# A change to a kernel

A Trainium2 kernel in raw Bass. Each change is traced through the code before it is run; then its result is given, and at the end why.

## The inputs

The reference program's inputs, by name, type and shape:

~~~text
x: float32 [4, 512, 512]
ctx_2048: float32 [4, 512, 512]
g_xattn: float32 [2]
g_ffn: float32 [2]
L0_xattn_w: float32 [512]
L0_xattn_u: float32 [512]
L0_ffn_w1: float32 [2048, 512]
L0_ffn_w2: float32 [2048, 512]
L0_ffn_w3: float32 [512, 2048]
L1_xattn_wq: float32 [512, 512]
L1_xattn_bq: float32 [512]
L1_xattn_wkv: float32 [1024, 512]
L1_xattn_bkv: float32 [1024]
L1_xattn_wp: float32 [512, 512]
L1_xattn_bp: float32 [512]
L1_ffn_gamma: float32 [512]
L1_ffn_W: float32 [512, 512]
~~~

## The kernel

This version passes the check below. Parts that the changes do not touch are left out, as marked.

~~~python
from contextlib import ExitStack
import concourse.bass as bass
# ... lines 3 to 8 stand in the diff
P = 128
BATCH, SEQ, D = 4, 512, 512
TOK = BATCH * SEQ // P
TB = SEQ // P
DB = D // P
FF = 2048
FB = FF // P
# ... lines 16 to 18 left out
HEADS, DH = 16, 32
HG = P // DH
SCALE = DH ** -0.5
RND = 12582912.0
XUP = 1024.0
WUP = 256.0
LN_EPS = 1e-5
def up_to(eng, sem, value):
    if isinstance(value, int) and value <= 0:
        return
    eng.wait_ge(sem, value)
class Chain:
    def __init__(self, eng, sem):
        self.eng, self.sem, self.base, self.n = eng, sem, 0, 0
    def link(self, ins):
        ins.then_inc(self.sem, 1)
        self.n += 1
        self.eng.wait_ge(self.sem, self.base + self.n)
    def turn(self, per_turn, k):
        self.before, self.per_turn = self.base + self.n, per_turn
        self.base, self.n = self.before + per_turn * k, 0
    def turns_over(self, turns):
        assert self.n == self.per_turn, (self.n, self.per_turn)
        self.base, self.n = self.before + turns * self.per_turn, 0
def flamingo_kernel(nc, x, ctx_2048, g_xattn, g_ffn, w, u, w1, w2, w3, wq, bq, wkv, bkv, wp, bp, gamma, wl, out):
    stack = ExitStack()
    with stack:
        def sb(name, shape, dt):
            return stack.enter_context(nc.sbuf_tensor(name, shape, dt))
        def sem(name):
            return stack.enter_context(nc.semaphore(name))
        x_rows = x.rearrange("b (t p) d -> p (b t) d", p=P)
        out_rows = out.rearrange("b (t p) d -> p (b t) d", p=P)
        ctx_rows = ctx_2048.rearrange("b (t p) d -> b p t d", p=P)
# ... lines 53 to 58 left out
        X = sb("X", [P, TOK, D], F32)
        WQT = sb("WQT", [P, DB, D], F16)
        WPT = sb("WPT", [P, DB, D], F16)
        WLT = sb("WLT", [P, DB, D], F16)
        id32 = sb("id32", [P, P], F32)
        id16 = sb("id16", [P, P], F16)
        ones = sb("ones", [P, P], F32)
        bv_all = sb("bv_all", [P, D], F32)
        bp_all = sb("bp_all", [P, D], F32)
        gam_all = sb("gam_all", [P, D], F32)
        swp_all = sb("swp_all", [P, D], F32)
        vec = sb("vec", [P, 64], F32)
# ... lines 71 to 92 stand in the diff
        W3T = A[:, 16384:24576].rearrange("p (k c) -> p k c", k=FB)
        wkv_raw = A[:, 0:8192].bitcast(F32)
        wkv_hi, wkv_lo = A[:, 8192:12288], A[:, 12288:16384]
# ... lines 96 to 100 left out
        def part(count, dt, pat=None, **kw):
            n16 = count * (2 if dt == F32 else 1)
            a = B[:, used[0]:used[0] + n16]
            used[0] += n16
            assert used[0] <= NB, used[0]
            if dt == F32:
                a = a.bitcast(F32)
            return a.rearrange(pat, **kw) if pat else a
        WKVH = part(DB * 2 * D, F16, "p (k c) -> p k c", k=DB)
        WKVL = part(DB * 2 * D, F16, "p (k c) -> p k c", k=DB)
        CTX = part(TB * D, F32, "p (t d) -> p t d", t=TB)
        XN = part(TB * D, F32, "p (t d) -> p t d", t=TB)
        VT = part(DB * SEQ, F32, "p (k s) -> p k s", k=DB)
        CH = part(DB * SEQ, F16, "p (k s) -> p k s", k=DB)
        CL = part(DB * SEQ, F16, "p (k s) -> p k s", k=DB)
# ... lines 116 to 125 stand in the diff
        VO = [part(512, F32) for _ in range(2)]
        ints = [XN[:, 0:2, :].rearrange("p t d -> p (t d)").bitcast(F16).rearrange("p (k d) -> p k d", k=DB),
                XN[:, 2:4, :].rearrange("p t d -> p (t d)").bitcast(F16).rearrange("p (k d) -> p k d", k=DB),
                CH]
        wl_raw = VT
# ... lines 131 to 141 left out
        at = used[0]
        KS = A[:, 0:8192].rearrange("p (h s) -> p h s", h=HEADS)
        QS = A[:, 8192:16384].rearrange("p (h s) -> p h s", h=HEADS)
        PR = [A[:, 16384 + 1024 * n:16384 + 1024 * (n + 1)].bitcast(F32) for n in range(8)]
        QALL = part(2 * DB * TOK * P, F16, "p (h k s) -> p h k s", h=2, k=DB)
        LX, LI = part(D, F32), part(D, F16)
        LT = part(D, F16, "p (k t) -> p k t", k=DB)
        SXB, DIAG = part(P, F32), part(P, F32)
        QF, QB = part(D, F32, "p (k t) -> p k t", k=DB), part(D, F32, "p (k t) -> p k t", k=DB)
        QM, QSC, QR = part(4, F32), part(4, F32), part(4, F32)
        VB = part(TB * D, F32, "p (t d) -> p t d", t=TB)
        NMX = part(16, F32, "p (t j) -> p t j", t=TB)
        NHL = part(32, F16, "p (t h j) -> p t h j", t=TB, h=2)
        CT = part(512, F16)
        OT, SM = part(512, F32), part(512, F32)
        RDEN = part(16, F32)
        sc3 = part(64, F32, "p (n t) -> p n t", t=TB)
        FV, FR, ZM, ZAM, ZR, ZSC = (sc3[:, n, 0:2] for n in range(6))
        OM, OSC, OR, OST = (part(TOK, F32) for _ in range(4))
# ... lines 161 to 168 left out
        Z = part(2 * D, F32, "p (t d) -> p t d", t=2)
        ZI = part(2 * D, F16, "p (t d) -> p t d", t=2)
        ZT = part(2 * D, F16, "p (n t) -> p n t", t=P)
        k_dram = nc.dram_tensor("k_parts", (BATCH, 2, D, SEQ), F16, kind="Internal").ap()
# ... lines 173 to 178 stand in the diff
        piece_in = [sem("piece_in0"), sem("piece_in1")]
        dve_step, act_step, pool_step = sem("dve_step"), sem("act_step"), sem("pool_step")
        vec_ps = sem("vec_ps")
        vec_dve, vec_act = sem("vec_dve"), sem("vec_act")
        stats_ready, rstd_ready = sem("stats_ready"), sem("rstd_ready")
        wkv_hi_done, wkv_lo_done, ints_done = sem("wkv_hi_done"), sem("wkv_lo_done"), sem("ints_done")
# ... lines 185 to 194 stand in the diff
        st2, rstd2, xhl = sem("st2"), sem("rstd2"), sem("xhl")
        pxn_done, xt_done, xu_done, lx_done = sem("pxn_done"), sem("xt_done"), sem("xu_done"), sem("lx_done")
# ... lines 197 to 231 left out
        def batches(eng, turn_):
            turn_(0, True, False)
            with eng.Fori(1, BATCH - 1) as b:
                turn_(b, False, False)
            turn_(BATCH - 1, False, True)
        def there(u):
            return not isinstance(u, int) or u >= 0
        def following(b, g):
            return (b, g + 1) if g < DB - 1 else (b + 1, 0)
        def x_turned(eng, k, a):
            eng.wait_ge(xT_in[a], (k + 1) * 16)
        def preceding(b, g):
            return (b, g - 1) if g else (b - 1, DB - 1)
        block = stack.enter_context(nc.Block())
        @block.sync
        def _(sp):
            for to, frm in ((vrows[0:4, :], by_block(w)), (vrows[4:8, :], by_block(u)), (vrows[8:12, :], by_block(bq)),
# ... lines 249 to 252 left out
                sp.dma_start(to, frm).then_inc(small_in, 16)
            sp.dma_start(wkv_raw.rearrange("p (k d) -> p k d", d=D), tiled(wkv)).then_inc(wkv_in, 16)
            sp.dma_start(X[:, 0:TB, :], x_rows[:, 0:TB, :]).then_inc(x_in[0], 16)
            sp.dma_start(CTX, ctx_rows[0]).then_inc(ctx_in, 16)
            sp.dma_start(wq_raw, tiled(wq)).then_inc(wqp_in, 16)
            sp.dma_start(wp_raw, tiled(wp)).then_inc(wqp_in, 16)
# ... lines 259 to 298 stand in the diff
            def turn_x(i, a):
                sp.wait_ge(xhi, i + 1)
# ... lines 301 to 351 left out
            def store(s, live):
                if live(s - LAG):
                    u = s - LAG
                    sp.wait_ge(z_added, u + 1)
                    sp.dma_start(out_rows[:, bass.ds(u * 2, 2), :], X[:, bass.ds(u * 2, 2), :]).then_inc(out_done, 16)
# ... lines 357 to 359 left out
        def _(pool):
            step = Chain(pool, pool_step)
            for t in (id32, id16):
                step.link(nc.gpsimd.memset(t[:, :], 0.0))
                nc.gpsimd.affine_select(out=t[:, :], in_=t[:, :], compare_op=ALU.not_equal, fill=1.0, base=0,
                                        pattern=[[-1, P]], channel_multiplier=1).then_inc(consts_set, 1)
            nc.gpsimd.memset(ones[:, :], 1.0).then_inc(consts_set, 1)
            nc.gpsimd.memset(eps[:, 0:4], LN_EPS)
# ... lines 368 to 382 stand in the diff
                pool.wait_ge(ctx_hi, s + 1)
                pool.wait_ge(ctx_vt, s + 1)
# ... lines 385 to 412 stand in the diff
                        up_to(pool, k_out[k % 2], 16 * (2 * b + k // 2))
                    else:
# ... lines 415 to 429 stand in the diff
                step.link(nc.gpsimd.tensor_tensor(rs1[:, 0:1], mv1[:, 0, 1:2], eps[:, 0:1], ALU.add))
                step.link(nc.gpsimd.tensor_tensor(rs1[:, 0:1], rs1[:, 0:1], half[:, 0:1], ALU.pow))
                step.link(nc.gpsimd.tensor_tensor(nm1[:, 0:1], mv1[:, 0, 0:1], rs1[:, 0:1], ALU.mult))
                nc.gpsimd.tensor_tensor(sh1[:, 0:1], held[:, 1:2], nm1[:, 0:1], ALU.subtract).then_inc(rstd2, 1)
            def prep_lo(i):
                pool.wait_ge(xhl, i + 1)
                pool.wait_ge(xhi, i + 1)
                nc.gpsimd.tensor_tensor(PHL[:, 1, :], PD, PHL[:, 0, :], ALU.subtract).then_inc(xlo, 1)
            def lo_part(i, j):
# ... lines 439 to 442 left out
                nc.gpsimd.tensor_tensor(HLb[j][:, 1, :], Db[j % 2], HLb[j][:, 0, :], ALU.subtract).then_inc(lo_done, 1)
            def q_rstd(u):
# ... lines 445 to 448 left out
                nc.gpsimd.tensor_tensor(sh1[:, 1:2], held[:, 1:2], nm1[:, 1:2], ALU.subtract).then_inc(rstd3, 1)
# ... lines 450 to 453 left out
            def x_bias(u):
                pool.wait_ge(qs3, u + 1)
                rows = X[:, bass.ds(u, 1), :].rearrange("p a d -> p (a d)")
                nc.gpsimd.tensor_tensor(rows, rows, bp_all[:, :], ALU.add).then_inc(x_biased, 1)
            def q_low(u):
                pool.wait_ge(q_hi, u + 1)
                nc.gpsimd.tensor_tensor(held[:, 0:1], held[:, 1:2], held[:, 1:2], ALU.add)
                cols = bass.ds(u * P, P)
# ... lines 462 to 504 left out
            def add_weights(b, first, last):
                for g in range(DB):
                    n = b * DB + g
                    for t in (1, 2):
                        for j in range(HG):
# ... lines 510 to 514 left out
                            nc.gpsimd.tensor_tensor(ACC[j], PR[j] if t == 1 else ACC[j], PR[(HG * t + j) % 8],
                                                    ALU.add).then_inc(acc_done, 1)
            batches(pool, add_weights)
            def out_step(s, live):
# ... lines 519 to 521 left out
                if live(s - 1):
# ... lines 523 to 528 left out
                    rows = X[:, bass.ds(u * 2, 2), :]
                    nc.gpsimd.tensor_tensor(rows, rows, RO, ALU.add).then_inc(x3_ready, 1)
            pipeline(pool, out_step)
        @block.scalar
        def _(act):
            step = Chain(act, act_step)
# ... lines 535 to 542 stand in the diff
                act.wait_ge(small_turned, g + 1)
                nc.scalar.copy(turned_rows(g), bank_rows(g)).then_inc(small_out_act, 1)
            act.wait_ge(swp_ps, 1)
            nc.scalar.copy(swp_all[:, :], bank[7][:, :]).then_inc(small_out_act, 1)
            act.wait_ge(vec_act, 2)
            act.wait_ge(consts_set, 4)
            def high_context(b):
                for k in range(DB):
                    act.wait_ge(vT_ps, b * DB + k + 1)
                    if k == 0:
# ... lines 553 to 596 stand in the diff
                                         scale=1.0 / WUP).then_inc(key_f, 1)
                    act.wait_ge(key_f, s + 1)
                    if isinstance(b, int):
                        up_to(act, k_out[k % 2], 16 * (2 * b + k // 2))
# ... lines 601 to 608 stand in the diff
                    for n in range(3):
                        ins = nc.scalar.activation(JUNK, wst[k % 2][:, n, :], ACT.Abs,
                                                   accum_out=absw[:, n, bass.ds(s, 1)])
                        if n < 2:
                            step.link(ins)
# ... lines 614 to 629 stand in the diff
                act.wait_ge(rstd2, i + 1)
                up_to(act, xt_done, i)
                nc.scalar.activation(PXN, row(i), ACT.Identity, bias=sh1[:, 0:1], scale=rs1[:, 0:1]).then_inc(pxn_done, 1)
            def prep_round(i):
                act.wait_ge(xt_done, i + 1)
                nc.scalar.activation(PT, PT, ACT.Copy, bias=RND).then_inc(xu_done, 1)
            def prep_hi(i):
                act.wait_ge(xhl, i + 1)
                nc.scalar.copy(PHL[:, 0, :], PD).then_inc(xhi, 1)
            def silu(c, q):
                act.wait_ge(a_ps, c + 1)
                up_to(act, h_done, c - 1)
                nc.scalar.activation(SAb[q], bank[q][:, :], ACT.Silu, scale=SA).then_inc(silu_done, 1)
            def round_up(c, q):
                act.wait_ge(t_done, c + 1)
                nc.scalar.activation(Tb[q], Tb[q], ACT.Copy, bias=RND).then_inc(u_done, 1)
            def high(i, j):
                act.wait_ge(d_done, FC * i + j + 1)
                up_to(act, hT_in[j], i * 16)
                nc.scalar.copy(HLb[j][:, 0, :], Db[j % 2]).then_inc(hi_done, 1)
# ... lines 650 to 662 left out
            def q_bias(u):
                act.wait_ge(qf_ready, u + 1)
                up_to(act, q_lo, u)
                for k in range(DB):
                    last_ = nc.scalar.activation(QB[:, k, :], QF[:, k, :], ACT.Identity, bias=BQ[:, k:k + 1],
                                                 scale=SWQP[:, k:k + 1])
# ... lines 669 to 712 left out
            q_norm(TOK - 1)
            q_bias(TOK - 2)
# ... lines 715 to 720 stand in the diff
                act.wait_ge(c_ps, n + 1)
                up_to(act, c_in, n * 32)
                nc.scalar.copy(CT[0:8, :], bank16[4][0:8, 0:512]).then_inc(ct_ready, 1)
            def ot_out(b, g):
# ... lines 725 to 727 left out
                nc.scalar.copy(OT, bank[6][:, :]).then_inc(ot_ready, 1)
            def attend(b, first, last):
                for g in range(DB):
                    n = b * DB + g
                    for t in range(TB):
# ... lines 733 to 735 left out
                        for j in range(HG):
# ... lines 737 to 743 left out
                            nc.scalar.activation(PR[(HG * t + j) % 8], bank[2 + j % 2][:, :], ACT.Exp,
                                                 scale=SCALE).then_inc(exp_done, 1)
# ... lines 746 to 748 left out
            def out_step(s, live):
# ... lines 750 to 754 left out
                if live(s - 1):
                    act.wait_ge(w_ps, s)
                    up_to(act, x3_ready, s - 1)
                    for t in range(2):
                        last = nc.scalar.activation(RO[:, t, :], bank[t][:, :], ACT.Copy,
                                                    scale=OST[:, bass.ds((s - 1) * 2 + t, 1)])
# ... lines 761 to 777 left out
        def _(pe):
            mm, turn = nc.tensor.matmul, nc.tensor.transpose
# ... lines 780 to 782 left out
            for g, (src, _, n) in enumerate(T_GROUPS):
# ... lines 784 to 789 left out
                if g >= 4:
                    pe.wait_ge(small_out_act if g % 2 == 0 else small_out_dve, (g - 4) // 2 + 1)
                if g == 12:
                    pass
                rows = src.rearrange("p (t k d) -> p t k d", k=DB, d=P)
# ... lines 795 to 799 left out
                if g == 7:
                    pe.wait_ge(wl_sum, 1)
                    pe.wait_ge(vec_dve, 1)
                    mm(bank[6][:, 0:1], ones[:, :], PART[:, 3:4], start=True, stop=True).then_inc(wl_mean_ps, 1)
            pe.wait_ge(swp_diag, 1)
            mm(bank[7][:, :], ones[:, :], T32[:, 2, :], start=True, stop=True).then_inc(swp_ps, 1)
            pe.wait_ge(small_out_act, 8)
            pe.wait_ge(small_out_dve, 7)
            def key_turn(b, k):
# ... lines 809 to 817 stand in the diff
                    pe.wait_ge(ctx_in, 16 * (b + 1))
                else:
                    pe.wait_ge(ctx_in, (b + 1) * 16)
                for k in range(DB):
# ... lines 822 to 827 stand in the diff
            def y_turn(s):
# ... lines 829 to 835 stand in the diff
            def mix(b, first, last):
                for k in range(DB):
                    s = b * DB + k
                    if not (last and k == DB - 1):
# ... lines 840 to 845 stand in the diff
                    for p, j in parts:
                        if k == 0 and p == 2 and j == 0:
                            pe.wait_ge(ctx_lo, DB * b + DB)
                        wt, cx = operands[p]
                        last_ = mm(bank[6][:, :], wt[:, j, k * P:k * P + P], cx[:, j, :],
                                   start=(p == 0 and j == 0), stop=(p == 2 and j == DB - 1))
                    last_.then_inc(key_ps, 1)
                    if k > 0:
                        y_turn(s - 1)
                    up_to(pe, val_sb, s)
                    for p, j in parts:
                        wt, cx = operands[p]
                        last_ = mm(bank[7][:, :], cx[:, j, k * P:k * P + P], wt[:, j, D:2 * D],
                                   start=(p == 0 and j == 0), stop=(p == 2 and j == DB - 1))
# ... lines 860 to 874 stand in the diff
            pe.wait_ge(means_in, 1)
            mm(bank[7][:, 0:3], ones[:, :], PART[:, 0:3], start=True, stop=True).then_inc(means_ps, 1)
# ... lines 877 to 905 left out
            def q_project(u):
                pe.wait_ge(lt_out, u + 1)
                up_to(pe, qf_ready, u)
                for k in range(DB):
                    for j in range(DB):
                        last_ = mm(bank[7][:, k * P:k * P + P], WQT[:, j, k * P:k * P + P], LT[:, j, :],
# ... lines 912 to 939 left out
            def rows(b, g, n):
# ... lines 941 to 947 left out
            def c_turn(b, g):
# ... lines 949 to 951 left out
                for t in range(TB):
                    last_ = turn(bank16[4][0:8, t * P:t * P + P], NHL[:, t, :, :].rearrange("p h j -> p (h j)"), id16[:, :])
# ... lines 954 to 961 left out
            def weigh(b, g, t):
# ... lines 963 to 966 left out
                for j in range(HG):
                    last_ = mm(bank[6][DH * j:DH * j + DH, :], VB[:, t, (HG * g + j) * DH:(HG * g + j + 1) * DH],
# ... lines 969 to 979 left out
            def o_turn(b, g):
# ... lines 981 to 983 left out
                for t in range(TB):
                    last_ = turn(bank[5][:, t * P:t * P + P], OT[:, t * P:t * P + P], id32[:, :])
                last_.then_inc(o_ps, 1)
            def sum_turn(b, g, final=False):
# ... lines 988 to 990 left out
                for t in range(TB):
                    last_ = turn(bank[4][:, t * P:t * P + P], SM[:, t * P:t * P + P], id32[:, :])
# ... lines 993 to 1035 left out
            def turn_pair(to, src, done):
                for t in range(2):
                    for k in range(DB):
                        last_ = turn(to[:, (DB * t + k) * P:(DB * t + k + 1) * P], src[:, t, k * P:k * P + P], id16[:, :])
                last_.then_inc(done, 1)
            def project(first_bank, src, wt, done):
                for t in range(2):
                    for k in range(DB):
                        last_ = mm(bank[first_bank + t][:, :], src[:, DB * t + k, :], wt[:, k, :],
# ... lines 1045 to 1066 left out
        def _(dve):
            step = Chain(dve, dve_step)
            link = step.link
            ts, tt, stt = nc.vector.tensor_scalar, nc.vector.tensor_tensor, nc.vector.scalar_tensor_tensor
            reduce, recip = nc.vector.tensor_reduce, nc.vector.reciprocal
            dve.wait_ge(small_in, 16 * NSMALL)
            dve.wait_ge(vec_ps, 1)
            link(nc.vector.tensor_copy(vec[:, 0:16], bank[6][:, 0:16]))
            link(ts(NWP, W_, 0.0, -1.0, ALU.max, ALU.mult))
# ... lines 1076 to 1082 stand in the diff
            stt(wkv_lo, wkv_raw, WUP, wkv_hi, ALU.mult, ALU.subtract).then_inc(wkv_lo_done, 1)
            for b in range(1):
                dve.wait_ge(x_in[b], 16)
                for t in range(TB):
                    last = nc.vector.bn_stats(st[:, TB * b + t, :], X[:, TB * b + t, :])
# ... lines 1088 to 1091 left out
            def small_out(g):
                dve.wait_ge(small_turned, g + 1)
                nc.vector.tensor_copy(turned_rows(g), bank_rows(g)).then_inc(small_out_dve, 1)
# ... lines 1095 to 1114 left out
            ts(ints[2], wl_raw, 1.0, None, ALU.min).then_inc(ints_done, 1)
            dve.wait_ge(consts_set, 4)
# ... lines 1117 to 1120 left out
            for b in range(1, BATCH):
# ... lines 1122 to 1125 left out
                for t in range(TB):
                    last = nc.vector.bn_aggr(mv[:, TB * b + t, :], st[:, TB * b + t, :])
                last.then_inc(stats_ready, 1)
            small_out(9)
            small_out(11)
# ... lines 1131 to 1176 stand in the diff
            reduce(PART[:, 0:3], absw[:, :, :], AX.X, ALU.add).then_inc(means_in, 1)
            dve.wait_ge(means_ps, 1)
            link(ts(MEAN[:, 0:3], bank[7][:, 0:3], 1.0 / (FF * D), 1e-30, ALU.mult, ALU.max))
            link(tt(C3, MEAN[:, 0:1], MEAN[:, 1:2], ALU.mult))
            link(ts(TMPS, C3, 8.0, None, ALU.mult))
# ... lines 1182 to 1185 left out
            link(ts(TMPS, MEAN[:, 0:1], 8.0 * XUP, None, ALU.mult))
            link(recip(C2, TMPS))
            link(ts(SA, MEAN[:, 0:1], 1.0 / XUP, None, ALU.mult))
            dve.wait_ge(mixed, 4 * BATCH)
            dve.wait_ge(key_lo, 4 * BATCH)
# ... lines 1191 to 1197 stand in the diff
            grouped = lambda a: a.rearrange("p (g e) -> p g e", g=NG)
            spread = lambda n: gsm[:, n, :].rearrange("p (g e) -> p g e", e=1).to_broadcast([P, NG, GS])
            def prep_stats(i):
                nc.vector.memset(held[:, 3:4], 0.0)
                link(nc.vector.bn_stats(st1[:, 0, :], X[:, bass.ds(i, 1), :].rearrange("p a d -> p (a d)")))
                nc.vector.memset(held[:, 2:3], 0.0)
                nc.vector.bn_aggr(mv1[:, 0, :], st1[:, 0, :]).then_inc(st2, 1)
            def prep_max(i):
# ... lines 1206 to 1210 left out
                tt(grouped(PT), grouped(PXN), spread(6), ALU.mult).then_inc(xt_done, 1)
            def prep_scaled(i):
                dve.wait_ge(xu_done, i + 1)
                up_to(dve, xlo, i)
                stt(grouped(PD), grouped(PT), RND, spread(7), ALU.subtract, ALU.mult).then_inc(xhl, 1)
            def hidden(c, q):
                dve.wait_ge(b_ps, c + 1)
                dve.wait_ge(silu_done, c + 1)
                stt(Hb[q], bank[2 + q][:, :], C2, SAb[q], ALU.mult, ALU.mult).then_inc(h_done, 1)
# ... lines 1220 to 1228 left out
            def residual(i, q):
# ... lines 1230 to 1233 left out
                rows = X[:, bass.ds(i, 1), :].rearrange("p a d -> p (a d)")
# ... lines 1235 to 1452 left out
~~~

## The check

Each version is built for the chip and then run in the instruction-level simulator with its race detector on. The run must end, and the outputs must be finite and agree with the reference within bounds. A version can fail by a data race, a semaphore race, a deadlock, NaN or inf, wrong values, a read of memory that it has not written, or a refusal by the build. The simulator fills memory that was never written with NaN and refuses most reads of bytes that still belong to an earlier tile. The race detector takes semaphore waits and drains, with what follows from them, as order. Queue order serves between TensorE's matmuls and transposes, except in the row-tile case below; on another engine it does not order a compute instruction's write after an earlier compute instruction's read, whatever the distance. It also counts as data races, when nothing orders them, two engines on one PSUM bank and 32-partition quadrant, reads included; two matmuls from different row tiles of one tiling mode into one bank and quadrant; and two Pool instructions in which different Q7 cores both read or both write the same 16 partitions, the cores being counted from each operand's start partition. A wait on an engine's compute instruction covers its earlier compute instructions. Most reads of SBUF or PSUM bytes last written under another tensor's name are refused, padding included.

## Change 1, to the kernel above

~~~diff
--- before.py
+++ after.py
@@ -3,6 +3,7 @@
 from concourse import mybir
 F32 = mybir.dt.float32
 F16 = mybir.dt.float16
+BF16 = mybir.dt.bfloat16
 ALU = mybir.AluOpType
 ACT = mybir.ActivationFunctionType
 AX = mybir.AxisListType
@@ -71,22 +72,22 @@
         W_, U_, BQ, BK = vec[:, 0:4], vec[:, 4:8], vec[:, 8:12], vec[:, 12:16]
         TG = vec[:, 16:20]
         NWP, UP = vec[:, 20:24], vec[:, 24:28]
-        DEC, US, UM = vec[:, 28:32], vec[:, 32:36], vec[:, 36:40]
+        DEC, US, LUM = vec[:, 28:32], vec[:, 32:36], vec[:, 36:40]
         ABSM, SWQP, RWQP = vec[:, 40:48], vec[:, 48:56], vec[:, 56:64]
         vrows = sb("vrows", [4 * DB, P], F32)
         ffs = sb("ffs", [P, 16], F32)
         PART, MEAN = ffs[:, 0:4], ffs[:, 4:8]
-        SA, C2, EPSH, C3, WS, LSC, TMPS = (ffs[:, n:n + 1] for n in range(8, 15))
+        SA, C2, EPSH, C3, WS, LSC, TMPS, NTG = (ffs[:, n:n + 1] for n in range(8, 16))
         absw = sb("absw", [P, 3, TOK], F32)
         st = sb("st", [P, TOK, 6], F32)
         mv = sb("mv", [P, TOK, 2], F32)
         rs = sb("rs", [P, TOK], F32)
-        shift = sb("shift", [P, TOK], F32)
         eps = sb("eps", [P, 8], F32)
         held = sb("held", [P, 4], F32)
         st1, mv1, rs1 = sb("st1", [P, TB, 6], F32), sb("mv1", [P, TB, 2], F32), sb("rs1", [P, TB], F32)
         sh1, nm1 = sb("sh1", [P, TB], F32), sb("nm1", [P, TB], F32)
         half = sb("half", [P, TOK], F32)
+        WG, WREST = sb("WG", [DB, 3, P], BF16), sb("WREST", [DB, P], F32)
         A = sb("A", [P, 24576], F16)
         W1T = A[:, 0:8192].rearrange("p (k f) -> p k f", k=DB)
         W2T = A[:, 8192:16384].rearrange("p (k f) -> p k f", k=DB)
@@ -116,10 +117,9 @@
         wst = [part(3 * 512, F32, "p (w d) -> p w d", w=3) for _ in range(2)]
         wsg = part(3 * 512, F16, "p (w d) -> p w d", w=3)
         T32 = part(10 * 512, F32, "p (n s) -> p n s", n=10)
-        E = [T32[:, 0, :], T32[:, 1, :]]
-        ER, FT, EV, SUMW, SUMV, IOTA, UE0, UEV = (T32[:, n, :] for n in range(2, 10))
-        UE = [UE0, part(512, F32)]
-        YT = part(512, F32)
+        UE, UEV = [T32[:, 0, :], T32[:, 1, :]], [T32[:, 2, :], T32[:, 3, :]]
+        YT, INV, IOTA = T32[:, 4, :], T32[:, 5, :], T32[:, 7, :]
+        GROW = T32[0:DB, 8:10, :].bitcast(F16).rearrange("p n (h s) -> p (n h) s", h=2)
         JUNK = part(512, F32)
         KF = part(512, F32)
         KHL = [part(2 * 512, F16, "p (h s) -> p h s", h=2) for _ in range(2)]
@@ -173,6 +173,7 @@
         v_dram = nc.dram_tensor("v_rows", (BATCH, SEQ, D), F32, kind="Internal").ap()
         bank = [stack.enter_context(nc.psum_tensor(f"bank{n}", [P, 512], F32)) for n in range(8)]
         bank16 = [t[:, :].bitcast(F16) for t in bank]
+        NUM, DEN, E = bank[3], bank[4], bank[5]
         consts_set, small_in, wkv_in, wqp_in, wl_in = sem("consts_set"), sem("small_in"), sem("wkv_in"), sem("wqp_in"), sem("wl_in")
         x_in = [sem(f"x_in{b}") for b in range(BATCH)]
         ctx_in = sem("ctx_in")
@@ -185,10 +186,12 @@
         wl_sum, wl_mean_ps, swp_diag, swp_ps = sem("wl_sum"), sem("wl_mean_ps"), sem("swp_diag"), sem("swp_ps")
         small_turned, small_out_act, small_out_dve = sem("small_turned"), sem("small_out_act"), sem("small_out_dve")
         vT_ps, ctx_hi, ctx_vt, ctx_lo = sem("vT_ps"), sem("ctx_hi"), sem("ctx_vt"), sem("ctx_lo")
-        xn_ready, kT_ps, exp_k, exp_f, e_ready = sem("xn_ready"), sem("kT_ps"), sem("exp_k"), sem("exp_f"), sem("e_ready")
+        xn_ready, kT_ps, e_ready, grow_set, grow_w = sem("xn_ready"), sem("kT_ps"), sem("e_ready"), sem("grow_set"), sem("grow_w")
         ev_ready, ue_ready, uev_ready, scans_done = sem("ev_ready"), sem("ue_ready"), sem("uev_ready"), sem("scans_done")
-        ratio_ready, y_ready, yT_ps, mixed = sem("ratio_ready"), sem("y_ready"), sem("yT_ps"), sem("mixed")
-        signs, abs_done, wT_ps, wT_out = sem("signs"), sem("abs_done"), sem("wT_ps"), sem("wT_out")
+        sums_done, den_set, num_set = sem("sums_done"), sem("den_set"), sem("num_set")
+        logs_done, inv_ready, trial_done, first_done = sem("logs_done"), sem("inv_ready"), sem("trial_done"), sem("first_done")
+        y_ready, yT_ps, mixed = sem("y_ready"), sem("yT_ps"), sem("mixed")
+        signs, abs_done, wT_in = sem("signs"), sem("abs_done"), sem("wT_in")
         key_ps, key_f, key_hi, key_lo, val_ps, val_sb = sem("key_ps"), sem("key_f"), sem("key_hi"), sem("key_lo"), sem("val_ps"), sem("val_sb")
         k_out, v_out = [sem("k_out0"), sem("k_out1")], [sem("v_out0"), sem("v_out1")]
         means_in, means_ps, ff_scales = sem("means_in"), sem("means_ps"), sem("ff_scales")
@@ -259,40 +262,36 @@
             sp.dma_start(wl_raw, tiled(wl)).then_inc(wl_in, 16)
             for b in range(1, BATCH):
                 sp.dma_start(X[:, TB * b:TB * b + TB, :], x_rows[:, TB * b:TB * b + TB, :]).then_inc(x_in[b], 16)
-            def pieces(b, k):
-                s = b * DB + k
-                if isinstance(s, int):
-                    up_to(sp, signs, s - 1)
-                    up_to(sp, abs_done, s - 1)
-                else:
-                    sp.wait_ge(signs, s - 1)
-                    sp.wait_ge(abs_done, s - 1)
-                dst = wst[k % 2]
+            def pieces(s):
+                up_to(sp, signs, s - 1)
+                up_to(sp, abs_done, s - 1)
+                b, k = divmod(s, DB)
                 for n, frm in enumerate((w1_rows[s], w2_rows[s], w3_rows[b][:, k * 512:k * 512 + 512])):
-                    sp.dma_start(dst[:, n, :], frm).then_inc(piece_in[k % 2], 16)
-            def stores(b, k):
-                s = b * DB + k
-                up_to(sp, key_hi, s + 1)
-                up_to(sp, key_lo, s + 1)
+                    sp.dma_start(wst[k % 2][:, n, :], frm).then_inc(piece_in[k % 2], 16)
+            def turn_weights(s):
+                sp.wait_ge(signs, s + 1)
+                b, k = divmod(s, DB)
+                for n, to in enumerate((W1T[:, :, s * P:s * P + P], W2T[:, :, s * P:s * P + P],
+                                        W3T[:, DB * k:DB * k + DB, b * P:b * P + P])):
+                    sp.dma_start_transpose(to, wsg[:, n, :]).then_inc(wT_in, 16)
+            def stores(s):
+                b, k = divmod(s, DB)
+                sp.wait_ge(key_hi, s + 1)
+                sp.wait_ge(key_lo, s + 1)
                 sp.dma_start(k_dram[b].rearrange("h (k p) s -> k p h s", p=P)[k], KHL[k % 2]).then_inc(k_out[k % 2], 16)
-                up_to(sp, val_sb, s + 1)
+                sp.wait_ge(val_sb, s + 1)
                 sp.dma_start(v_dram[b].rearrange("(t p) d -> t p d", p=P)[k], VO[k % 2]).then_inc(v_out[k % 2], 16)
-            def mix(b, last):
-                pieces(b, 0)
-                pieces(b, 1)
-                if not last:
-                    sp.wait_ge(vT_ps, DB * b + DB)
-                    sp.dma_start(CTX, ctx_rows[b + 1]).then_inc(ctx_in, 16)
-                stores(b, 0)
-                pieces(b, 2)
-                stores(b, 1)
-                pieces(b, 3)
-                stores(b, 2)
-                stores(b, 3)
-            mix(0, False)
-            with sp.Fori(1, BATCH - 1) as b:
-                mix(b, False)
-            mix(BATCH - 1, True)
+            pieces(0)
+            for s in range(DB * BATCH):
+                if s + 1 < DB * BATCH:
+                    pieces(s + 1)
+                if s % DB == 0 and s // DB + 1 < BATCH:
+                    sp.wait_ge(vT_ps, s + DB)
+                    sp.dma_start(CTX, ctx_rows[s // DB + 1]).then_inc(ctx_in, 16)
+                if s > 0:
+                    stores(s - 1)
+                turn_weights(s)
+            stores(DB * BATCH - 1)
             for p in range(2):
                 sp.wait_ge(k_out[p], 16 * 8)
                 sp.wait_ge(v_out[p], 16 * 8)
@@ -368,15 +367,17 @@
             nc.gpsimd.memset(eps[:, 4:8], 1e-6)
             nc.gpsimd.memset(held[:, :], 0.0)
             step.link(nc.gpsimd.memset(half[:, :], -0.5))
-            nc.gpsimd.iota(IOTA, pattern=[[1, SEQ]], base=0, channel_multiplier=0,
-                           allow_small_or_imprecise_dtypes=True).then_inc(consts_set, 1)
+            step.link(nc.gpsimd.iota(IOTA, pattern=[[1, SEQ]], base=0, channel_multiplier=0,
+                                     allow_small_or_imprecise_dtypes=True))
+            for k in range(DB):
+                nc.gpsimd.affine_select(out=GROW[:, k, :], in_=IOTA[0:DB, :], compare_op=ALU.is_equal, fill=0.0, base=-k,
+                                        pattern=[[0, SEQ]], channel_multiplier=1).then_inc(grow_set, 1)
+            nc.gpsimd.memset(held[:, :], 0.0).then_inc(consts_set, 1)
             for b in range(BATCH):
                 cols = slice(TB * b, TB * b + TB)
                 pool.wait_ge(stats_ready, b + 1)
                 step.link(nc.gpsimd.tensor_scalar(rs[:, cols], mv[:, cols, 1], 1.0, LN_EPS, ALU.mult, ALU.add))
                 step.link(nc.gpsimd.tensor_tensor(rs[:, cols], rs[:, cols], half[:, cols], ALU.pow))
-                step.link(nc.gpsimd.tensor_tensor(shift[:, cols], mv[:, cols, 0], rs[:, cols], ALU.mult))
-                nc.gpsimd.tensor_scalar(shift[:, cols], shift[:, cols], -1.0, 0.0, ALU.mult, ALU.add).then_inc(rstd_ready, 1)
             pool.wait_ge(vec_act, 2)
             def low_context(b, k):
                 s = b * DB + k
@@ -385,28 +386,29 @@
                 if k == 0:
                     up_to(pool, val_ps, DB * b)
                 nc.gpsimd.tensor_tensor(CL[:, k, :], VT[:, k, :], CH[:, k, :], ALU.subtract).then_inc(ctx_lo, 1)
-            def weights(b, k):
+            def numerators(b, k):
                 s = b * DB + k
-                pool.wait_ge(exp_k, s + 1)
-                pool.wait_ge(exp_f, s + 1)
-                up_to(pool, scans_done, s - 1)
-                up_to(pool, ue_ready, s)
-                nc.gpsimd.tensor_tensor(E[k % 2], ER, FT, ALU.mult).then_inc(e_ready, 1)
-                pool.wait_ge(e_ready, s + 1)
-                up_to(pool, y_ready, s - 1)
-                nc.gpsimd.tensor_tensor(UE[k % 2], E[k % 2], UM[:, k:k + 1].to_broadcast([P, SEQ]),
-                                        ALU.mult).then_inc(ue_ready, 1)
+                pool.wait_ge(ctx_vt, s + 1)
+                pool.wait_ge(ue_ready, s + 1)
+                up_to(pool, num_set, s - 1)
+                nc.gpsimd.tensor_tensor(UEV[k % 2], UE[k % 2], VT[:, k, :], ALU.mult).then_inc(uev_ready, 1)
+            def normed(b):
+                up_to(pool, kT_ps, DB * b)
+                for t in range(TB):
+                    i = b * TB + t
+                    last_ = nc.gpsimd.tensor_scalar(XN[:, t, :], X[:, bass.ds(i, 1), :].rearrange("p a d -> p (a d)"),
+                                                    mv[:, bass.ds(i, 1), 0], rs[:, bass.ds(i, 1)], ALU.subtract, ALU.mult)
+                last_.then_inc(xn_ready, 1)
             def mix(b, first, last):
                 for k in range(DB):
                     s = b * DB + k
-                    pool.wait_ge(ev_ready, s + 1)
-                    up_to(pool, y_ready, s)
-                    nc.gpsimd.tensor_tensor(UEV, EV, UM[:, k:k + 1].to_broadcast([P, SEQ]), ALU.mult).then_inc(uev_ready, 1)
+                    if k < DB - 1:
+                        numerators(b, k + 1)
                     if k == 0:
                         low_context(b, 2)
                         low_context(b, 3)
-                    if not (last and k == DB - 1):
-                        weights(*following(b, k))
+                    if k == 2 and not last:
+                        normed(b + 1)
                     pool.wait_ge(key_f, s + 1)
                     pool.wait_ge(key_hi, s + 1)
                     if isinstance(b, int):
@@ -415,15 +417,14 @@
                         pool.wait_ge(k_out[k % 2], (2 * b + k // 2) * 16)
                     nc.gpsimd.tensor_tensor(KHL[k % 2][:, 1, :], KF, KHL[k % 2][:, 0, :],
                                             ALU.subtract).then_inc(key_lo, 1)
-                    pool.wait_ge(ratio_ready, s + 1)
-                    up_to(pool, yT_ps, s)
-                    nc.gpsimd.tensor_tensor(YT, UEV, UE[k % 2], ALU.mult).then_inc(y_ready, 1)
                     if k == DB - 1 and not last:
                         low_context(b + 1, 0)
+                        numerators(b + 1, 0)
                         low_context(b + 1, 1)
+            normed(0)
+            numerators(0, 0)
             low_context(0, 0)
             low_context(0, 1)
-            weights(0, 0)
             batches(pool, mix)
             def prep(i):
                 pool.wait_ge(st2, i + 1)
@@ -535,8 +536,9 @@
             act.wait_ge(wkv_in, 16)
             nc.scalar.activation(wkv_hi, wkv_raw, ACT.Copy, scale=WUP).then_inc(wkv_hi_done, 1)
             act.wait_ge(vec_dve, 1)
-            nc.scalar.activation(vec[:, 28:40], vec[:, 28:40], ACT.Exp).then_inc(vec_act, 1)
+            nc.scalar.activation(vec[:, 28:36], vec[:, 28:36], ACT.Exp).then_inc(vec_act, 1)
             nc.scalar.activation(TG, TG, ACT.Tanh).then_inc(vec_act, 1)
+            nc.scalar.preload_act_table_set("natural_log_exp_and_others")
             act.wait_ge(wl_in, 16)
             nc.scalar.activation(T32[:, 2:6, :], wl_raw, ACT.Abs, accum_out=PART[:, 3:4]).then_inc(wl_sum, 1)
             for g in range(0, len(T_GROUPS), 2):
@@ -553,44 +555,43 @@
                         up_to(act, val_ps, DB * b)
                     nc.scalar.copy(CH[:, k, :], bank[1 + k % 2][:, :]).then_inc(ctx_hi, 1)
                     if k == 0:
-                        up_to(act, ratio_ready, DB * b)
+                        up_to(act, num_set, DB * b)
                         up_to(act, ctx_lo, DB * b)
                     nc.scalar.copy(VT[:, k, :], bank[1 + k % 2][:, :]).then_inc(ctx_vt, 1)
-            def normed(b):
-                act.wait_ge(rstd_ready, BATCH)
-                up_to(act, kT_ps, DB * b)
-                for t in range(TB):
-                    i = b * TB + t
-                    last_ = nc.scalar.activation(XN[:, t, :], X[:, bass.ds(i, 1), :].rearrange("p a d -> p (a d)"),
-                                                 ACT.Identity, bias=shift[:, bass.ds(i, 1)], scale=rs[:, bass.ds(i, 1)])
-                last_.then_inc(xn_ready, 1)
-            def exponentials(b, k):
+            def first_weights(b, k):
                 s = b * DB + k
                 act.wait_ge(kT_ps, s + 1)
-                up_to(act, e_ready, s)
-                nc.scalar.activation(ER, bank[0][:, :], ACT.Exp).then_inc(exp_k, 1)
-                nc.scalar.activation(FT, IOTA, ACT.Exp, scale=NWP[:, k:k + 1]).then_inc(exp_f, 1)
-            def weights_out(b, k):
+                up_to(act, den_set, s - 1)
+                up_to(act, uev_ready, s - 1)
+                nc.scalar.activation(UE[k % 2], bank[0][:, :], ACT.Exp, bias=LUM[:, k:k + 1]).then_inc(ue_ready, 1)
+            def weights(b, k):
                 s = b * DB + k
-                act.wait_ge(wT_ps, s + 1)
-                rows = bass.ds(s * P, P)
-                nc.scalar.copy(W1T[:, :, rows], bank16[4][:, 0:512].rearrange("p (k r) -> p k r", k=DB))
-                nc.scalar.copy(W2T[:, :, rows], bank16[4][:, 512:1024].rearrange("p (k r) -> p k r", k=DB))
-                nc.scalar.copy(W3T[:, DB * k:DB * k + DB, bass.ds(b * P, P)],
-                               bank16[5][:, 0:512].rearrange("p (k r) -> p k r", k=DB)).then_inc(wT_out, 1)
+                up_to(act, sums_done, s)
+                up_to(act, ev_ready, s)
+                nc.scalar.activation(E[:, :], bank[0][:, :], ACT.Exp).then_inc(e_ready, 1)
+            def inverse(b, k):
+                s = b * DB + k
+                act.wait_ge(den_set, s + 1)
+                up_to(act, trial_done, s)
+                up_to(act, first_done, s)
+                nc.scalar.activation(INV, DEN[:, :], ACT.Ln).then_inc(logs_done, 1)
+                act.wait_ge(logs_done, s + 1)
+                nc.scalar.activation(INV, INV, ACT.Exp, scale=-1.0).then_inc(inv_ready, 1)
             def mix(b, first, last):
                 for k in range(DB):
                     s = b * DB + k
-                    if not (last and k == DB - 1):
-                        exponentials(*following(b, k))
                     if isinstance(b, int):
                         up_to(act, piece_in[k % 2], 48 * (2 * b + k // 2 + 1))
+                        up_to(act, wT_in, 48 * s)
                     else:
                         act.wait_ge(piece_in[k % 2], (2 * b + k // 2 + 1) * 48)
-                    up_to(act, wT_ps, s)
+                        act.wait_ge(wT_in, (b * DB + k) * 48)
                     nc.scalar.activation(wsg, wst[k % 2], ACT.Sign).then_inc(signs, 1)
-                    if not (first and k == 0):
-                        weights_out(*preceding(b, k))
+                    if not (last and k == DB - 1):
+                        first_weights(*following(b, k))
+                    inverse(b, k)
+                    if not (last and k == DB - 1):
+                        weights(*following(b, k))
                     act.wait_ge(key_ps, s + 1)
                     up_to(act, key_lo, s)
                     nc.scalar.activation(KF, bank[6][:, :], ACT.Identity, bias=BK[:, k:k + 1],
@@ -601,8 +602,6 @@
                     else:
                         act.wait_ge(k_out[k % 2], (2 * b + k // 2) * 16)
                     nc.scalar.copy(KHL[k % 2][:, 0, :], KF).then_inc(key_hi, 1)
-                    if k == 2 and not last:
-                        normed(b + 1)
                     if k == DB - 1 and not last:
                         high_context(b + 1)
                     up_to(act, abs_done, s)
@@ -614,16 +613,16 @@
                         else:
                             ins.then_inc(abs_done, 1)
             act.wait_ge(small_out_dve, 7)
-            normed(0)
             high_context(0)
-            exponentials(0, 0)
+            first_weights(0, 0)
+            weights(0, 0)
             mix(0, True, False)
             with act.Fori(1, BATCH - 1) as b:
                 step.turn(2 * DB, b - 1)
                 mix(b, False, False)
             step.turns_over(BATCH - 2)
             mix(BATCH - 1, False, True)
-            weights_out(BATCH - 1, DB - 1)
+            nc.scalar.preload_act_table(ACT.Silu)
             act.wait_ge(ff_scales, 1)
             row = lambda i: X[:, bass.ds(i, 1), :].rearrange("p a d -> p (a d)")
             def prep_norm(i):
@@ -715,6 +714,7 @@
             q_round(TOK - 1)
             q_operands(TOK - 1)
             q_bias(TOK - 1)
+            nc.scalar.preload_act_table(ACT.Exp)
             act.wait_ge(area_free, 1)
             def c_out(b, g):
                 n = b * DB + g
@@ -809,9 +809,13 @@
                 s = b * DB + k
                 if k == 0:
                     pe.wait_ge(xn_ready, b + 1)
-                up_to(pe, exp_k, s)
+                up_to(pe, ue_ready, s)
+                up_to(pe, e_ready, s)
+                for n in range(3):
+                    mm(bank[0][:, :], WG[:, n, :], GROW[:, k, :], start=(n == 0), stop=False)
                 for t in range(TB):
-                    last_ = turn(bank[0][:, t * P:t * P + P], XN[:, t, k * P:k * P + P], id32[:, :])
+                    last_ = mm(bank[0][:, t * P:t * P + P], XN[:, t, k * P:k * P + P], id32[:, :],
+                               start=False, stop=(t == TB - 1))
                 last_.then_inc(kT_ps, 1)
             def context_turn(b):
                 if isinstance(b, int):
@@ -822,6 +826,8 @@
                     s = b * DB + k
                     up_to(pe, ctx_hi, s - 1)
                     up_to(pe, ctx_vt, s - 1)
+                    if k == 1:
+                        up_to(pe, mixed, DB * b - 1)
                     for t in range(TB):
                         last_ = turn(bank[1 + k % 2][:, t * P:t * P + P], CTX[:, t, k * P:k * P + P], id32[:, :])
                     last_.then_inc(vT_ps, 1)
@@ -829,7 +835,7 @@
                 pe.wait_ge(y_ready, s + 1)
                 up_to(pe, mixed, s)
                 for t in range(TB):
-                    last_ = turn(bank[3][:, t * P:t * P + P], YT[:, t * P:t * P + P], id32[:, :])
+                    last_ = turn(bank[2][:, t * P:t * P + P], YT[:, t * P:t * P + P], id32[:, :])
                 last_.then_inc(yT_ps, 1)
             parts = [(p, j) for p in range(3) for j in range(DB)]
             operands = ((WKVH, CH), (WKVL, CH), (WKVH, CL))
@@ -840,6 +846,7 @@
                         key_turn(*following(b, k))
                     if k == 0:
                         up_to(pe, ctx_hi, DB * b + DB)
+                        up_to(pe, ctx_vt, DB * b + DB)
                     if k == 0 and not first:
                         y_turn(s - 1)
                     up_to(pe, key_f, s)
@@ -860,15 +867,9 @@
                     last_.then_inc(val_ps, 1)
                     if k == DB - 1 and not last:
                         context_turn(b + 1)
-                    pe.wait_ge(signs, s + 1)
-                    up_to(pe, wT_out, s)
-                    for n in range(3):
-                        for j in range(DB):
-                            q = DB * n + j
-                            last_ = turn(bank16[4 + q // 8][:, q % 8 * P:q % 8 * P + P], wsg[:, n, j * P:j * P + P],
-                                         id16[:, :])
-                    last_.then_inc(wT_ps, 1)
             context_turn(0)
+            pe.wait_ge(grow_set, DB)
+            pe.wait_ge(grow_w, 1)
             key_turn(0, 0)
             batches(pe, mix)
             y_turn(DB * BATCH - 1)
@@ -1076,7 +1077,14 @@
             link(tt(UP, U_, NWP, ALU.subtract))
             ts(DEC, W_, 0.0, None, ALU.min)
             ts(US, UP, 0.0, -1.0, ALU.max, ALU.mult)
-            ts(UM, UP, 0.0, None, ALU.min).then_inc(vec_dve, 1)
+            ts(LUM, UP, 0.0, None, ALU.min).then_inc(vec_dve, 1)
+            link(ts(WREST[:, :], vrows[0:DB, :], 0.0, -1.0, ALU.max, ALU.mult))
+            for n in range(3):
+                last = nc.vector.tensor_copy(WG[:, n, :], WREST[:, :])
+                if n < 2:
+                    link(last)
+                    link(tt(WREST[:, :], WREST[:, :], WG[:, n, :], ALU.subtract))
+            last.then_inc(grow_w, 1)
             def stats(i):
                 nc.vector.bn_stats(st[:, bass.ds(i, 1), :], X[:, bass.ds(i, 1), :])
             dve.wait_ge(wkv_hi_done, 1)
@@ -1131,46 +1139,61 @@
             small_out(13)
             dve.wait_ge(small_out_act, 8)
             dve.wait_ge(vec_act, 2)
-            dve.wait_ge(rstd_ready, BATCH)
+            link(ts(NTG, TG[:, 0:1], -1.0, None, ALU.mult))
             def residual(b, k):
                 dve.wait_ge(yT_ps, b * DB + k + 1)
                 rows = X[:, bass.ds(b * TB, TB), k * P:k * P + P]
-                stt(rows, bank[3][:, :].rearrange("p (t c) -> p t c", t=TB), TG[:, 0:1], rows,
+                stt(rows, bank[2][:, :].rearrange("p (t c) -> p t c", t=TB), NTG, rows,
                     ALU.mult, ALU.add).then_inc(mixed, 1)
+            def ratio(b, k):
+                s = b * DB + k
+                dve.wait_ge(inv_ready, s + 1)
+                tt(DEN[:, :], DEN[:, :], INV, ALU.mult).then_inc(trial_done, 1)
+                dve.wait_ge(num_set, s + 1)
+                tt(NUM[:, :], NUM[:, :], INV, ALU.mult).then_inc(first_done, 1)
+                dve.wait_ge(trial_done, s + 1)
+                dve.wait_ge(first_done, s + 1)
+                up_to(dve, yT_ps, s)
+                stt(YT[:, 0:1], DEN[:, SEQ - 1:SEQ], 2.0, NUM[:, SEQ - 1:SEQ], ALU.subtract, ALU.mult)
+                stt(YT[:, 1:SEQ], DEN[:, 0:SEQ - 1], 2.0, NUM[:, 0:SEQ - 1], ALU.subtract, ALU.mult).then_inc(y_ready, 1)
+            def values(b, k):
+                dve.wait_ge(val_ps, b * DB + k + 1)
+                if isinstance(b, int):
+                    up_to(dve, v_out[k % 2], 16 * (2 * b + k // 2))
+                else:
+                    dve.wait_ge(v_out[k % 2], (2 * b + k // 2) * 16)
+                stt(VO[k % 2], bank[7][:, :], 1.0 / WUP, bv_all[:, :], ALU.mult, ALU.add).then_inc(val_sb, 1)
             def mix(b, first, last):
                 for k in range(DB):
                     s = b * DB + k
+                    if not (first and k == 0):
+                        ratio(*preceding(b, k))
+                    dve.wait_ge(e_ready, s + 1)
+                    nc.vector.tensor_tensor_scan(DEN[:, :], DEC[:, k:k + 1].to_broadcast([P, SEQ]), E[:, :], 0.0,
+                                                 ALU.mult, ALU.add).then_inc(sums_done, 1)
                     dve.wait_ge(ctx_vt, s + 1)
-                    dve.wait_ge(e_ready, s + 1)
-                    up_to(dve, uev_ready, s)
-                    tt(EV, E[k % 2], VT[:, k, :], ALU.mult).then_inc(ev_ready, 1)
-                    nc.vector.tensor_tensor_scan(SUMW, DEC[:, k:k + 1].to_broadcast([P, SEQ]), E[k % 2], 0.0,
-                                                 ALU.mult, ALU.add)
+                    tt(NUM[:, :], E[:, :], VT[:, k, :], ALU.mult).then_inc(ev_ready, 1)
+                    dve.wait_ge(sums_done, s + 1)
+                    dve.wait_ge(ue_ready, s + 1)
+                    stt(DEN[:, 0:SEQ - 1], DEN[:, 0:SEQ - 1], US[:, k:k + 1], UE[k % 2][:, 1:SEQ], ALU.mult, ALU.add)
+                    nc.vector.memset(DEN[:, SEQ - 1:SEQ], 1.0).then_inc(den_set, 1)
                     dve.wait_ge(ev_ready, s + 1)
-                    nc.vector.tensor_tensor_scan(SUMV, DEC[:, k:k + 1].to_broadcast([P, SEQ]), EV, 0.0,
+                    nc.vector.tensor_tensor_scan(NUM[:, :], DEC[:, k:k + 1].to_broadcast([P, SEQ]), NUM[:, :], 0.0,
                                                  ALU.mult, ALU.add).then_inc(scans_done, 1)
+                    if not (first and k == 0):
+                        values(*preceding(b, k))
                     dve.wait_ge(scans_done, s + 1)
-                    dve.wait_ge(ue_ready, s + 1)
-                    stt(UE[k % 2][:, 1:SEQ], SUMW[:, 0:SEQ - 1], US[:, k:k + 1], UE[k % 2][:, 1:SEQ], ALU.mult, ALU.add)
                     dve.wait_ge(uev_ready, s + 1)
-                    stt(UEV[:, 1:SEQ], SUMV[:, 0:SEQ - 1], US[:, k:k + 1], UEV[:, 1:SEQ], ALU.mult, ALU.add)
-                    nc.vector.memset(UE[k % 2][:, 0:1], 1.0)
-                    link(nc.vector.tensor_copy(UEV[:, 0:1], VT[:, k, 0:1]))
-                    recip(UE[k % 2], UE[k % 2]).then_inc(ratio_ready, 1)
+                    stt(NUM[:, 0:SEQ - 1], NUM[:, 0:SEQ - 1], US[:, k:k + 1], UEV[k % 2][:, 1:SEQ], ALU.mult, ALU.add)
+                    nc.vector.tensor_copy(NUM[:, SEQ - 1:SEQ], VT[:, k, 0:1]).then_inc(num_set, 1)
                     if not (first and k == 0):
                         residual(*preceding(b, k))
-                    dve.wait_ge(val_ps, s + 1)
-                    if isinstance(b, int):
-                        up_to(dve, v_out[k % 2], 16 * (2 * b + k // 2))
-                    else:
-                        dve.wait_ge(v_out[k % 2], (2 * b + k // 2) * 16)
-                    stt(VO[k % 2], bank[7][:, :], 1.0 / WUP, bv_all[:, :], ALU.mult, ALU.add).then_inc(val_sb, 1)
             mix(0, True, False)
             with dve.Fori(1, BATCH - 1) as b:
-                step.turn(DB, b - 1)
                 mix(b, False, False)
-            step.turns_over(BATCH - 2)
             mix(BATCH - 1, False, True)
+            values(BATCH - 1, DB - 1)
+            ratio(BATCH - 1, DB - 1)
             residual(BATCH - 1, DB - 1)
             link(tt(bp_all[:, :], bp_all[:, :], TG[:, 1:2].to_broadcast([P, D]), ALU.mult))
             dve.wait_ge(abs_done, DB * BATCH)
@@ -1191,7 +1214,7 @@
             for n in range(2):
                 dve.wait_ge(k_out[n], 16 * 8)
                 dve.wait_ge(v_out[n], 16 * 8)
-            dve.wait_ge(wT_out, 4 * BATCH)
+            dve.wait_ge(wT_in, 48 * DB * BATCH)
             link(ts(TMPS, MEAN[:, 0:1], 1.0, None, ALU.mult))
             ts(TMPS, MEAN[:, 0:1], 1.0, None, ALU.mult).then_inc(ff_scales, 1)
             dve.wait_ge(ff_scales, 1)
~~~

### Trace

1. Hunks in order.
 - Names: `LUM` replaces `UM`; new `NTG`, `WG` and `WREST`; `shift` removed.
 - T32: `UE` rows 0-1, `UEV` rows 2-3, `YT` row 4, `INV` row 5, `IOTA` row 7, `GROW` rows 8-9 on partitions 0-3.
 - PSUM: `NUM, DEN, E = bank[3], bank[4], bank[5]`; new semaphores such as `sums_done`, `den_set`, `num_set`, `inv_ready`, `wT_in`.
 - sync: weight turns become `dma_start_transpose` from `wsg`; loops unrolled.
 - gpsimd: builds `GROW`, takes over `normed` (writes `XN`) and `numerators`.
 - scalar: `first_weights`, `weights` and `inverse` (Ln, then Exp), with table preloads.
 - tensor: `key_turn` accumulates growth plus keys in bank 0; `y_turn` moves to bank 2; weight turns go.
 - vector: builds `WG`; new `ratio`, `values` and scans in PSUM; the final wait is on `wT_in`.

2. Constants. Does `consts_set` still reach 4? Two affine_selects, `ones`, and the final `memset(held...)` give 4. `held` is written twice, but the linked waits on `half` and the iota lie between, and a wait covers earlier instructions. `GROW` keeps `IOTA` only where partition minus k is 0, so row k holds 0..511, exact in F16. `WG` comes from `vrows[0:DB]`, three BF16 pieces of -max(w,0), linked at each stage. The sum in bank 0 is therefore key + NWP·t. PE waits `grow_set` 4 and `grow_w` 1. What other early use rows 8-9 have is in left-out lines.

3. `key_turn`. The first growth matmul has start=True over all 512 columns; the others and the four key matmuls have start=False. The Trainium skill's PSUM page says writes without `first_mm` add where the bit is set, and the bit is set everywhere by then. PE waits `ue_ready` s and `e_ready` s before overwriting bank 0. This closes.

4. sync and transposes. For s=0: `pieces(0)`, `pieces(1)` with no wait (s-1=0), CTX for b=1 after `vT_ps` 4, then `turn_weights(0)` after `signs` 1. ACT's Sign at s=1 waits `wT_in` 48, which is three full transposes. At s=7 it waits 336 through the loop value. The last total is 48·16=768, the DVE wait. All transposes issue from SP, one stream.

5. Is there a cycle? Take s=3, the batch edge. PE `context_turn(1)` k=1 waits `mixed` 3, from `residual` of s=2, which DVE issues at s=3. That needs `yT_ps` 3, given by `y_turn(2)` earlier in PE's s=3. ACT `high_context(1)` waits `num_set` 4, which needs `uev_ready` 4, issued by Pool at k=2. `y_turn(3)` follows waits on `ctx_hi` 8 and `ctx_vt` 8, so bank 2 is free. At s=0, `inverse` waits `den_set` 1, which needs `e_ready` 1, `ctx_vt` 1 and `ue_ready` 1. No cycle appears here.

6. Pool's `normed(0)`. `ints[0]` and `ints[1]` are F16 views of `XN`. Who holds this write behind the PE turns that read them? Before, ACT ran it after `act.wait_ge(small_out_dve, 7)`. Now Pool has waited on `stats_ready` 4 and `vec_act` 2 only, as `up_to(kT_ps, 0)` returns. DVE gives the last `stats_ready` before `small_out(9)`, `small_out(11)` and `small_out(13)`. If groups 8-11 read `ints[0]` and `ints[1]`, PE reads race with Pool's write. `T_GROUPS` is left out, so this is likely rather than fully shown.

7. DVE, s=0. Scan writes `DEN`; `tt(NUM, E, VT)` writes `NUM`; each is waited on (`sums_done`, `ev_ready`, `scans_done`) before the next in-place step. ACT reads `DEN` after `den_set`, while DVE works in bank 3. `trial_done` waits on `inv_ready`. Within the trip the reads after writes close.

8. DVE, s=1, across trips. `ratio(0)` ends with `stt(YT[:, 1:SEQ], DEN[:, 0:SEQ - 1], 2.0, NUM[:, 0:SEQ - 1], ...).then_inc(y_ready, 1)`, reading banks 4 and 3. The next lines are `dve.wait_ge(e_ready, s + 1)` and the scan that writes `DEN[:, :]`. Does `e_ready` 2 follow from the `YT` read? ACT issues `weights(1)` after `inverse(0)`, waiting on `sums_done` 1 and `ev_ready` 1, all before `ratio(0)` finishes. It does not. `y_ready` is waited on by PE alone. DVE learns of it only after the scan and the `NUM` product, first through its own wait on `sums_done` 2.

9. The check does not let queue order put a write after an earlier read on VectorE. The same bytes, `DEN[:, 0:512]`, are read by the two `stt`s and overwritten by the scan. `tt(NUM[:, :], E[:, :], VT[:, k, :], ...)` overwrites `NUM` likewise: its added wait is `ctx_vt` 2, from the early copies in `high_context(0)`. So both pairs are unordered on every schedule, at s=1 to 15.

10. Legality of that `stt`. Both tensors, `DEN` and `NUM`, are PSUM. The Trainium skill's PSUM page says VectorE may take at most one tensor input from PSUM, the second being read as zeros with no error reported. On that account `YT` would be zero and `X` would miss the mixing term: wrong values, if the simulator models it. A refusal by the builder is possible, though the page speaks of silence. Apart from the one-column `stt` into `YT[:, 0:1]`, the other new VectorE instructions have at most one tensor input in PSUM.

11. Sign and refinement: (den·inv − 2)·num·inv is minus the corrected quotient, and `NTG` is −TG, so `residual` restores the sign. The rotated column (511 holding t=0) matches `YT[:, 0:1]` from `SEQ-1`.

12. Weighing. Certain on every schedule: the unordered `DEN` and `NUM` overwrites after `ratio`'s reads. Likely and earlier: `normed(0)` over `XN`. Both are data races. The two-PSUM-input `stt` would show as wrong values later, or as a refusal if the builder tests it. The forecast is a data race.

Verdict before the run: it fails with a data race (chance of passing: 5 in 100).

### Result

The version was refused by the build.

~~~text
AssertionError: scalar_tensor_tensor: in0 and in1 cannot both be in PSUM; an instruction reads at most one non-scalar input from PSUM (copy one to SBUF first)
  line 1067, in flamingo_kernel: @block.vector
  line 1191, in _: mix(0, True, False)
  line 1170, in mix: ratio(*preceding(b, k))
  line 1158, in ratio: stt(YT[:, 1:SEQ], DEN[:, 0:SEQ - 1], 2.0, NUM[:, 0:SEQ - 1], ALU.subtract, ALU.mult).then_inc(y_ready, 1)
~~~

## Trying a fix

Step 10 names the refused instruction: `in0` and `in1` at line 1158 are `DEN` and `NUM`, both PSUM. The product must move to SBUF; `INV` is free after `trial_done`. The repair also orders steps 8 and 9's overwrites, and step 6's likely `XN` race.

~~~diff
--- before.py
+++ after.py
@@ -422,4 +422,5 @@
                         numerators(b + 1, 0)
                         low_context(b + 1, 1)
+            pool.wait_ge(small_out_dve, 7)
             normed(0)
             numerators(0, 0)
@@ -1151,10 +1152,11 @@
                 tt(DEN[:, :], DEN[:, :], INV, ALU.mult).then_inc(trial_done, 1)
                 dve.wait_ge(num_set, s + 1)
-                tt(NUM[:, :], NUM[:, :], INV, ALU.mult).then_inc(first_done, 1)
                 dve.wait_ge(trial_done, s + 1)
+                tt(INV, NUM[:, :], INV, ALU.mult).then_inc(first_done, 1)
                 dve.wait_ge(first_done, s + 1)
                 up_to(dve, yT_ps, s)
-                stt(YT[:, 0:1], DEN[:, SEQ - 1:SEQ], 2.0, NUM[:, SEQ - 1:SEQ], ALU.subtract, ALU.mult)
-                stt(YT[:, 1:SEQ], DEN[:, 0:SEQ - 1], 2.0, NUM[:, 0:SEQ - 1], ALU.subtract, ALU.mult).then_inc(y_ready, 1)
+                stt(YT[:, 0:1], DEN[:, SEQ - 1:SEQ], 2.0, INV[:, SEQ - 1:SEQ], ALU.subtract, ALU.mult)
+                stt(YT[:, 1:SEQ], DEN[:, 0:SEQ - 1], 2.0, INV[:, 0:SEQ - 1], ALU.subtract, ALU.mult).then_inc(y_ready, 1)
+                dve.wait_ge(y_ready, s + 1)
             def values(b, k):
                 dve.wait_ge(val_ps, b * DB + k + 1)
~~~

Each `stt` in `ratio` now has one PSUM input. `trial_done` orders the overwrite of `INV`, and the next `inverse` waits for `den_set`, which follows both reads. The `y_ready` wait closes the `DEN` and `NUM` overwrites. Pool's new wait needs nothing Pool gives later, so no cycle appears. The remaining risk is a hidden fault: early users of `T32` rows 8-9, or the mixed accumulation in bank 0. A pass is somewhat likelier than not. Chance of passing: 66 in 100.

The patched version passed the check.

The build accepts the patched version and the check passes; it was not run on a chip. The patch cures the fault: the first quotient goes to `INV` in SBUF, and the running sums stay in PSUM. It gives up the freedom of the second product to start before `trial_done`, and the scan now waits for `y_ready`. That wait and Pool's were not tested alone; Pool's rests on a guess at the left-out `T_GROUPS`. No further printed place needs mending.

## Why change 1 failed

The deciding rule is in the message: "an instruction reads at most one non-scalar input from PSUM". The Trainium skill's PSUM page states the same limit for VectorE. Before the change the sums, `UE` and `UEV` lay in SBUF, so the `stt`s on them read SBUF only, and the last product was a Pool `tensor_tensor` on SBUF tiles. The two `stt`s in `ratio` are new.

`mix(0, True, False)` skips `ratio` at k = 0 and calls it at k = 1 through `preceding`. The one-column `stt(YT[:, 0:1], ...)` just before has the same two homes; likely the check at the call treats a one-column operand as a scalar.

On a chip. The build refuses this version, so no program exists and nothing reaches a chip.

The trace in hindsight. Step 10 found the instruction and the rule, but gave the refusal too little weight: "A refusal by the builder is possible, though the page speaks of silence." That silence describes the chip; a build can still refuse the operands. Step 12 then ranked the `stt` below the races and forecast a data race, which was wrong. A refusal comes before any simulation, so an illegal operand pair, certain from the printed bank assignments, had to be ranked above every race.

Step 8's unordered overwrite of `DEN` was not run. The patched version adds `dve.wait_ge(y_ready, s + 1)` at the end of `ratio`, which orders it and the overwrite of `NUM`. Step 9's "unordered on every schedule" and step 12's "Certain on every schedule" therefore stand untested.

Step 6's worry about `normed(0)` was not run either. The patched version adds a Pool wait on `small_out_dve` 7 before it, so its pass does not show whether the race was there.

To carry over. When a change moves working buffers into PSUM, list the home of both tensor inputs of each VectorE instruction on them; two non-scalar inputs in PSUM are refused by the build, which comes before any race.
